# A change to a kernel

A Trainium2 kernel in raw Bass for eight cores. Each change is traced through the code before it is run; then its result is given, and at the end why.

## The inputs

From the reference program:

~~~python
kernel_name = 'mk_adj_resnorm_d1_adj_256_2a7fae'
_drawn_inputs = setup_inputs
def setup_inputs(seed: int = 0):
    np.random.seed(seed)
    _w = jnp.asarray
    def _rec_inputs():
        import jax
        import jax.numpy as jnp
        _gk = jax.random.key(seed)
        x = -0.0005207 + 1.001 * jax.random.normal(jax.random.fold_in(_gk, 1), (8, 2048, 256), jnp.float32)
        _w = (1.0 + jnp.arange(2048, dtype=jnp.float32)) ** -0.5
        _w = _w / _w.mean()
        _pij = jnp.clip(0.0078125 * _w[:, None] * _w[None, :], 0.0, 1.0)
        _a = jax.random.uniform(jax.random.fold_in(_gk, 2), (8, 2048, 2048)) < _pij
        adj = _a.astype(jnp.int32)
        return x, adj
    x, adj = _rec_inputs()
    def _L0_gnn_setup():
        import jax, jax.numpy as jnp
        import numpy as np
        B, N, D = (8, 1024, 256)
        H, HO = (4, 64)
        T = 5
        NEG = -1000000000.0
        EPS = 1e-06
        key = jax.random.key(seed)
        ks = jax.random.split(key, 6)
        nodes_embed = jax.random.normal(ks[0], (B, N, D), dtype=jnp.float32)
        node_adj = jax.random.randint(ks[1], (B, N, N), 0, T + 1)
        W = jax.random.normal(ks[2], (H, D, HO), dtype=jnp.float32) * (1.0 / np.sqrt(D))
        a_src = jax.random.normal(ks[3], (H, T, HO), dtype=jnp.float32) * 0.1
        a_dst = jax.random.normal(ks[4], (H, T, HO), dtype=jnp.float32) * 0.1
        bias = jnp.zeros((H, HO), dtype=jnp.float32)
        ln_gamma = jnp.ones((H, HO), dtype=jnp.float32)
        ln_beta = jnp.zeros((H, HO), dtype=jnp.float32)
        return {'nodes_embed': nodes_embed, 'node_adj': node_adj, 'W': W, 'a_src': a_src, 'a_dst': a_dst, 'bias': bias, 'ln_gamma': ln_gamma, 'ln_beta': ln_beta}
    _L0_gnn_all = _L0_gnn_setup()
    _L0_gnn_in = {k: v for k, v in _L0_gnn_all.items() if k in ('W', 'a_src', 'a_dst', 'bias', 'ln_gamma', 'ln_beta', )}
    del _L0_gnn_all
    return {
        "x": x,
        "adj": adj,
        "L0_gnn_W": _L0_gnn_in["W"],
        "L0_gnn_a_src": _L0_gnn_in["a_src"],
        "L0_gnn_a_dst": _L0_gnn_in["a_dst"],
        "L0_gnn_bias": _L0_gnn_in["bias"],
        "L0_gnn_ln_gamma": _L0_gnn_in["ln_gamma"],
        "L0_gnn_ln_beta": _L0_gnn_in["ln_beta"],
    }
def setup_inputs(seed=0):
    import zlib
    import numpy as np
    out = dict(_drawn_inputs(seed))
    spreads = {'L0_gnn_bias': (0.0, 0.1), 'L0_gnn_ln_gamma': (1.0, 0.2), 'L0_gnn_ln_beta': (0.0, 0.1)}
    factors = {}
    for name, (base, spread) in spreads.items():
        noise = np.random.default_rng([zlib.crc32(name.encode()), seed]).standard_normal(out[name].shape)
        drawn = base * np.exp(spread * noise) if base else spread * noise
        out[name] = jnp.asarray(drawn.astype(out[name].dtype))
    for name, factor in factors.items():
        out[name] = (out[name] * factor).astype(out[name].dtype)
    return out
~~~

## The kernel

This version passes the check below. Parts that the changes do not touch are left out, as marked.

~~~python
import numpy as np
from contextlib import ExitStack
import concourse.bass as bass
from concourse import mybir
F32 = mybir.dt.float32
F16 = mybir.dt.float16
BF16 = mybir.dt.bfloat16
F8 = mybir.dt.float8e4
U32 = mybir.dt.uint32
I32 = mybir.dt.int32
ALU = mybir.AluOpType
ACT = mybir.ActivationFunctionType
AX = mybir.AxisListType
CORES = 8
P = 128
EDGE4 = 0x38383838
NOT_EDGE4 = 0xC7C7C7C7
BIG = 2.0 ** 100
# ... lines 19 to 25 left out
SPAN_LIMIT = 11.0
LOW_LIMIT = 60.0
SIZE_LIMIT = 1e6
# ... lines 29 to 40 stand in the diff
    def rebase(self, base):
        self.base, self.n = base, 0
    def chain(self, eng, ins):
        ins.then_inc(self.sem, 1)
        self.n += 1
        eng.wait_ge(self.sem, self.base + self.n)
def wait(eng, sem, value):
# ... lines 48 to 57 stand in the diff
    TILES = N // P
    Q = TILES // 4
    HALF = N // HALVES
    HT = HALF // P
    UNITS = HALVES * H
    E1 = HO + 1
    SC = 2 * H
    WE = D + SC
    assert (N, D, H, HO) == (2048, 256, 4, 64) and TILES * SC == P
    TAIL = [(0, 4), (4, 4)]
    ctx = ExitStack()
    with ctx:
        def sb(name, shape, dt=F32):
            return ctx.enter_context(nc.sbuf_tensor(name, shape, dt))
        def sem(name):
            return ctx.enter_context(nc.semaphore(name))
        Mt = sb("Mt", [P, HALVES, Q, HALF, 4], F8)
        Gm = sb("Gm", [P, MASK_SLOTS, HALF, 4], F8)
# ... lines 76 to 81 stand in the diff
        xr = xT[:].rearrange("p q k i -> p (q k i)").rearrange("p (t d) -> p t d", d=D)
        low = sb("low", [P, HT, E1])
# ... lines 84 to 90 stand in the diff
        dd = sb("dd", [P, H, TILES])
        sm = sb("sm", [P, H, TILES])
        hf = sb("hf", [P, H, E1])
        hpart = sb("hpart", [P, H, E1], BF16)
        hs = sb("hs", [P, H, E1], BF16)
        gammaB = sb("gammaB", [P, D])
        betaB = sb("betaB", [P, D])
        biasB = sb("biasB", [P, D])
# ... lines 99 to 103 left out
        pm = sb("pm", [P, 2 * SC])
        mx = sb("mx", [2 * SC, 1])
        mmb = sb("mmb", [P, 2 * SC])
        rd = sb("rd", [P, HT])
        st = sb("st", [P, HT * 2, 6])
        lnT = sb("lnT", [P, 3, HT * 2])
# ... lines 110 to 116 stand in the diff
        rs2 = sb("rs2", [P, HT])
        rst = sb("rst", [P, HT])
        rsh = sb("rsh", [P, HT])
# ... lines 120 to 123 left out
        xpart = sb("xpart", [P, KB, Q])
# ... lines 125 to 129 left out
        acc = ctx.enter_context(nc.psum_tensor("acc", [P, 8, 512], F32))
        tiles = acc[:].rearrange("p b (t e) -> p (b t) e", t=2)
        SPREAD, MISC = 4, 6
# ... lines 133 to 149 stand in the diff
        sB_set = sem("sB_set")
        s_full = sem("s_full")
        s_out = sem("s_out")
# ... lines 153 to 169 left out
        x_prep = sem("x_prep")
        u_done = sem("u_done")
        v_cmp = sem("v_cmp")
        gl_done = sem("gl_done")
# ... lines 174 to 178 left out
        res = sem("res")
        var2 = sem("var2")
# ... lines 181 to 183 left out
        vart = sem("vart")
# ... lines 185 to 193 left out
        def edge_words(m):
            return Mt[:, m // Q, m % Q].rearrange("p i c -> p (i c)").bitcast(U32)
        def mask_words(t, k):
            return t[:, k % MASK_SLOTS].rearrange("p i c -> p (i c)").bitcast(U32)
        def rows_of(t):
            return t[0].rearrange("(t p) d -> p t d", p=P)
        cmp_count = [sum(sum(c > 0 for c in DVE_SHARE[m]) for m in range(n)) for n in range(UNITS + 1)]
        ln_index = {(half, h0): half * 2 + i for half in range(HALVES) for i, (h0, _) in enumerate(LN_HEADS[half])}
# ... lines 202 to 207 stand in the diff
            for j in range(2, Q):
                sp.dma_start(xT[:, j], x_cols[j]).then_inc(x_in[j], 16)
            sp.wait_ge(rows_set, 1)
# ... lines 211 to 213 left out
            def load_scores(n):
                half, h = n // H, n % H
# ... lines 216 to 218 left out
                src = flat[h, 0:1, half * HALF:(half + 1) * HALF]
# ... lines 220 to 222 left out
            for dst, src in ((biasB, bias), (gammaB, gamma), (betaB, beta)):
                sp.dma_start(dst[:], src.rearrange("(o h) e -> o (h e)", o=1).to_broadcast([P, D])).then_inc(const_in, 16)
            sp.wait_ge(h_full, TILES)
            sp.wait_ge(sB_full, 4)
            sp.wait_ge(x_summed, Q)
            for half in range(HALVES):
                sp.dma_start(xr[:, half * HT:(half + 1) * HT, :], rows_of(x)[:, half * HT:(half + 1) * HT, :]
                             ).then_inc(xr_in[half], 16)
            for n in range(H, UNITS):
                load_scores(n)
            def store(ready, value, t0, nt):
                sp.wait_ge(ready, value)
                sp.dma_start(rows_of(out)[:, t0:t0 + nt, :], xr[:, t0:t0 + nt, :]).then_inc(y_out, 16)
            store(y_done, 1, 0, HT)
# ... lines 237 to 252 stand in the diff
            pool.wait_ge(made, 1)
            def load_edges(m):
                pool.dma_start(Mt[:, m // Q, m % Q], adj_cols[m]).then_inc(adj_in[m], 16)
# ... lines 256 to 263 stand in the diff
                return G.tensor_tensor(lo, t, hi, ALU.subtract)
            def residual_in(half):
                pool.wait_ge(xr_in[half], 16)
                for t in range(half * HT, (half + 1) * HT, 2):
                    v = xr[:, t:t + 2, :]
                    chain(G.tensor_tensor(v, v, betaB[:].unsqueeze(1).to_broadcast([P, 2, D]), ALU.add))
            def head_apply(half, h0):
                nh, index = dict(LN_HEADS[half])[h0], ln_index[half, h0]
# ... lines 272 to 274 left out
                for h in range(h0, h0 + nh):
                    each = lambda t: t[:, index, h - h0:k:nh].unsqueeze(2).to_broadcast(shape)
                    v = hx[:, half * HT:(half + 1) * HT, h, 0:HO]
                    y = xr[:, half * HT:(half + 1) * HT, h * HO:(h + 1) * HO]
                    chain(G.tensor_tensor(v, v, each(lnM), ALU.subtract))
                    chain(G.tensor_tensor(v, v, each(rs1), ALU.mult))
                    chain(G.tensor_tensor(v, v, gammaB[:, h * HO:(h + 1) * HO].unsqueeze(1).to_broadcast(shape), ALU.mult))
                    last = G.tensor_tensor(y, y, v, ALU.add)
                    if h < h0 + nh - 1:
                        chain(last)
                last.then_inc(res, 1)
# ... lines 286 to 289 left out
            for q in range(Q):
                pool.wait_ge(h_out, FEATURE_ORDER.index(4 * q + 3) + 1)
                chain(operands(0, 0, 4 * q, 4))
                operands(0, 1, 4 * q, 4).then_inc(x_prep0, 1)
                pool.wait_ge(x_prep0, q + 1)
            load_edges(7)
# ... lines 296 to 302 stand in the diff
            residual_in(1)
            head_apply(0, 0)
            head_apply(0, 2)
# ... lines 306 to 308 left out
        def _(act):
            act.dma_start(wc[:], w_cols).then_inc(w_in, 16)
            def sum_features(j):
                act.wait_ge(x_in[j], 16)
                junk = Gm[:, j].rearrange("p i c -> p (i c)").bitcast(F32).rearrange("p (k i) -> p k i", k=KB)
                for kb in range(KB):
                    last = nc.scalar.activation(junk[:, kb], xT[:, j, kb, :], ACT.Copy,
                                                accum_out=xpart[:, kb, j:j + 1])
                last.then_inc(x_summed, 1)
            def compare(n, q):
# ... lines 319 to 326 left out
                wait(act, gl_done, k - 3)
                for c in range(4 - DVE_SHARE[n][q]):
                    last = nc.scalar.activation(Us[q][:, :, c], sB[:, h, :], ACT.Relu,
                                                bias=dpos[:, h, 4 * q + c:4 * q + c + 1], scale=BIG, saturate=False)
                last.then_inc(u_done, 1)
            def deviation(src, dst, src_sem, dst_sem, value, eps):
                act.wait_ge(src_sem, value)
                nc.scalar.activation(dst, src, ACT.Sqrt, bias=eps[:, 0:1], scale=1.0).then_inc(dst_sem, 1)
            def head_deviation(half, h0):
                index, k = ln_index[half, h0], HT * dict(LN_HEADS[half])[h0]
                deviation(lnV[:, index, 0:k], rs1[:, index, 0:k], var1, std1, index + 1, epsH)
            def normalise(half, t0, nt, rs, value):
                act.wait_ge(nm_done, value)
                for t in range(t0, t0 + nt):
                    v = xr[:, half * HT + t, :]
                    last = nc.scalar.activation(v, v, ACT.Identity, bias=nmr[:, half, t:t + 1], scale=rs[:, t:t + 1])
# ... lines 343 to 345 left out
            for j in range(Q):
                sum_features(j)
            for n in range(UNITS):
                for q in range(Q):
# ... lines 350 to 352 left out
                        for dst, src, scale in ((Bx[:, 0], dd[:], 1.0), (Bx[:, 1], dd[:], SLOPE), (rowf[:], sm[:], SLOPE - 1.0)):
                            nc.scalar.activation(dst, src, ACT.Exp, scale=scale).then_inc(exp_done, 1)
                    if (n, q) == (4, 0):
# ... lines 356 to 364 stand in the diff
                deviation(mvh[:, t0:t0 + nt, 1], rsh[:, t0:t0 + nt], varh, stdh, g + 1, epsH)
                deviation(mvt[:, t0:t0 + nt, 1], rst[:, t0:t0 + nt], vart, stdt, g + 1, epsO)
                if g == 0:
# ... lines 368 to 382 stand in the diff
            def spread_scores(h, c):
                pe.wait_ge(x_in[c], 16)
                for kb in range(KB):
                    w = We[:, kb, D + 2 * h:D + 2 * h + 1].to_broadcast([P, P])
                    last = nc.tensor.matmul(acc[:, SPREAD + c, :], w, xT[:, c, kb, :], start=(kb == 0), stop=(kb == KB - 1))
                last.then_inc(sB_full, 1)
            def scores(q):
                pe.wait_ge(x_in[q], 16)
                for c in range(4):
                    for kb in range(KB):
                        last = nc.tensor.matmul(acc[:, MISC + q % 2, c * SC:(c + 1) * SC], xT[:, q, kb, c * P:(c + 1) * P],
                                                We[:, kb, D:WE], start=(kb == 0), stop=(kb == KB - 1))
                last.then_inc(s_full, 1)
            def project(i):
                t = FEATURE_ORDER[i]
                cols = WE if t >= HT else D
                wait(pe, h_out, i - 3)
                pe.wait_ge(x_in[t // 4], 16)
                for kb in range(KB):
                    last = nc.tensor.matmul(acc[:, i % 4, 0:cols], xT[:, t // 4, kb, t % 4 * P:(t % 4 + 1) * P],
                                            We[:, kb, 0:cols], start=(kb == 0), stop=(kb == KB - 1))
# ... lines 404 to 413 left out
            nc.tensor.transpose(acc[0:2 * SC, MISC, 0:P], pm[:], ident[:]).then_inc(pm_turned, 1)
            nc.tensor.transpose(acc[:, MISC + 1, 0:P], sd[:].rearrange("p h s t -> p (h s t)"), ident[:]).then_inc(sd_turned, 1)
# ... lines 416 to 428 left out
            for kb in range(KB):
                last = nc.tensor.matmul(acc[:, MISC + 1, 0:D], xtot[:, kb:kb + 1].to_broadcast([P, P]), We[:, kb, 0:D],
                                        start=(kb == 0), stop=(kb == KB - 1))
            last.then_inc(mean_full, 1)
            pe.wait_ge(h_out, TILES)
            def sums(n, q):
                h, k = n % H, 4 * n + q
                pe.wait_ge(gl_done, k + 1)
                if n == 0:
                    pe.wait_ge(x_prep0, q + 1)
                elif n < H and q % 2 == 0:
                    pe.wait_ge(x_prep, 2 * (n - 1) + q // 2 + 1)
# ... lines 441 to 446 left out
                for t in range(HT):
                    to = tiles[:, 8 * (n % 2) + t]
                    for c in range(4):
# ... lines 450 to 455 stand in the diff
                                         skip_group_check=True)
                        last = nc.tensor.matmul(to[:, E1:2 * E1], lower, v[:, 3 * E1:4 * E1], start=False,
                                                stop=(q == Q - 1 and c == 3), skip_group_check=True)
                    if q == Q - 1:
                        last = nc.tensor.matmul(to[:, 0:E1], ones[:], hs[:, h, :], start=False, stop=True, skip_group_check=True)
                    if t % 4 == 3:
                        last.then_inc(used, 1)
            for n in range(UNITS):
                for q in range(Q):
# ... lines 465 to 467 left out
            nc.tensor.matmul(acc[0:1, 0, 0:1], guard[:, 0:1], guard[:, 1:2], start=True, stop=True).then_inc(flag_sum, 1)
        @block.vector
        def _(dve):
# ... lines 471 to 473 left out
            def chain(ins):
                vs.chain(dve, ins)
            def take_scores(q):
                dve.wait_ge(s_full, q + 1)
                src = acc[:, MISC + q % 2, 0:4 * SC].rearrange("p (t h s) -> p h s t", t=4, h=H)
                V.tensor_scalar(sd[:, :, :, 4 * q:4 * q + 4], src, QUANTUM, QUANTUM, ALU.add, ALU.subtract).then_inc(s_out, 1)
                dve.wait_ge(s_out, q + 1)
                positions(q)
            def take_spread(h):
                for c in range(2):
                    dve.wait_ge(sB_full, 2 * h + c + 1)
                    V.tensor_scalar(sB[:, h, 512 * c:512 * (c + 1)], acc[:, SPREAD + c, :], QUANTUM, QUANTUM,
                                    ALU.add, ALU.subtract).then_inc(sB_set, 1)
            def positions(q):
                V.tensor_scalar(dpos[:, :, 4 * q:4 * q + 4], sd[:, :, 1, 4 * q:4 * q + 4], BIG, None, ALU.mult).then_inc(d_done, 1)
            def take_features(i):
                t = FEATURE_ORDER[i]
                dve.wait_ge(h_full, i + 1)
                last = V.tensor_copy(hx[:, t, :, 0:HO], acc[:, i % 4, 0:D].rearrange("p (h e) -> p h e", h=H))
                if t >= HT:
                    last = V.tensor_scalar(sd[:, :, :, t], acc[:, i % 4, D:WE].rearrange("p (h s) -> p h s", s=2), QUANTUM, QUANTUM,
                                           ALU.add, ALU.subtract)
                last.then_inc(h_out, 1)
            def compare(n, q):
                h = n % H
                if DVE_SHARE[n][q] == 0:
# ... lines 500 to 504 left out
                for c in range(4 - DVE_SHARE[n][q], 4):
# ... lines 506 to 509 left out
            def masks(n, q):
                m, k = n // H * Q + q, 4 * n + q
                if n % H == 0:
                    dve.wait_ge(adj_in[m], 16)
                wait(dve, v_cmp, compares[0])
# ... lines 515 to 521 stand in the diff
                chain(V.tensor_tensor(seen[:], edge_words(0) if m == 1 else seen[:], edge_words(m), ALU.bitwise_or))
            def evacuate(n, t0, nt):
                half, h = n // H, n % H
                a = tiles[:, 8 * (n % 2) + t0:8 * (n % 2) + t0 + nt]
                factors = rowf[:, h, half * HT + t0:half * HT + t0 + nt].unsqueeze(2).to_broadcast([P, nt, E1])
                w = low[:, t0:t0 + nt]
                dve.wait_ge(used, 8 * n + 6 + (t0 + nt) // 4)
                chain(V.tensor_tensor(w, a[:, :, E1:2 * E1], factors, ALU.mult))
                chain(V.tensor_tensor(a[:, :, 0:E1], a[:, :, 0:E1], w, ALU.add))
            def finish(n, t0, nt):
                half, h = n // H, n % H
                a = tiles[:, 8 * (n % 2) + t0:8 * (n % 2) + t0 + nt]
                v, r = a[:, :, 0:HO], rd[:, t0:t0 + nt]
                chain(V.reciprocal(r, a[:, :, HO]))
                chain(V.tensor_tensor(v, v, r.unsqueeze(2).to_broadcast([P, nt, HO]), ALU.mult))
                chain(V.tensor_tensor(v, v, biasB[:, h * HO:(h + 1) * HO].unsqueeze(1).to_broadcast([P, nt, HO]), ALU.add))
                dst = hx[:, half * HT + t0:half * HT + t0 + nt, h, 0:HO]
                last = V.scalar_tensor_tensor(dst, v, 0.0, dst, ALU.max, ALU.add)
# ... lines 540 to 549 left out
            def head_stats(half, h0):
                nh, index = dict(LN_HEADS[half])[h0], ln_index[half, h0]
                k = HT * nh
                for i in range(k):
                    last = V.bn_stats(st[:, i, :], hx[:, half * HT + i // nh, h0 + i % nh, 0:HO])
                chain(last)
                V.tensor_tensor(lnT[:, 0, 0:k], st[:, 0:k, 1], st[:, 0:k, 4], ALU.subtract)
                V.tensor_tensor(lnT[:, 1, 0:k], st[:, 0:k, 2], st[:, 0:k, 5], ALU.add)
                chain(V.tensor_tensor(lnT[:, 2, 0:k], st[:, 0:k, 1], st[:, 0:k, 4], ALU.add))
                V.tensor_scalar(lnM[:, index, 0:k], lnT[:, 2, 0:k], 0.5, None, ALU.mult)
                chain(V.tensor_tensor(lnT[:, 0, 0:k], lnT[:, 0, 0:k], lnT[:, 0, 0:k], ALU.mult))
                chain(V.scalar_tensor_tensor(lnT[:, 1, 0:k], lnT[:, 0, 0:k], HO / 4.0, lnT[:, 1, 0:k], ALU.mult, ALU.add))
                V.tensor_scalar(lnV[:, index, 0:k], lnT[:, 1, 0:k], 1.0 / HO, None, ALU.mult).then_inc(var1, 1)
            def head_factors(half, h0):
# ... lines 564 to 575 stand in the diff
                dve.wait_ge(std_sem, value)
                r = rs[:, t0:t0 + nt]
                chain(V.reciprocal(r, r))
                V.scalar_tensor_tensor(nmr[:, half, t0:t0 + nt], m[:, t0:t0 + nt, 0], -1.0, r, ALU.mult, ALU.mult
                                       ).then_inc(nm_done, 1)
            def largest(i, t0, nt):
                V.tensor_reduce(guard[:, 12 + i:13 + i], hx[:, t0:t0 + nt, :, 0:HO], AX.XYZ, ALU.max, apply_absolute_value=True)
            def mean_parts():
                dve.wait_ge(mean_full, 1)
                dve.wait_ge(made, 1)
                V.tensor_scalar(place[:, 0:1], ident[:, 1:2], ident[:, 2:3], -1.0, ALU.add, ALU.mult)
                V.tensor_scalar(place[:, 1:2], ident[:, 2:3], -1.0, None, ALU.mult)
                V.tensor_tensor(place[:, 2:3], ident[:, 0:1], ident[:, 1:2], ALU.add)
                chain(V.tensor_scalar(hf[:, :, 0:HO], acc[:, MISC + 1, 0:D].rearrange("p (h e) -> p h e", h=H), TINY, None, ALU.mult))
                V.tensor_tensor(place[:, 2:3], place[:, 2:3], ident[:, 2:3], ALU.add)
                chain(V.tensor_copy(hpart[:], hf[:]))
                chain(V.scalar_tensor_tensor(hf[:], hpart[:], place[:, 0:1], hf[:], ALU.mult, ALU.add))
                chain(V.tensor_copy(hpart[:], hf[:]))
                chain(V.scalar_tensor_tensor(hf[:], hpart[:], place[:, 1:2], hf[:], ALU.mult, ALU.add))
                V.tensor_scalar(hs[:], hf[:], place[:, 2:3], None, ALU.mult).then_inc(hs_done, 1)
            def score_guard():
                V.tensor_tensor(guard[:, 4:8], mmb[:, 1:SC:2], mmb[:, SC + 1:2 * SC:2], ALU.add)
                chain(V.tensor_tensor(guard[:, 8:12], mmb[:, SC:2 * SC:2], mmb[:, 1:SC:2], ALU.subtract))
# ... lines 599 to 605 left out
            def edge_guard():
                chain(V.tensor_scalar(seen[:], seen[:], NOT_EDGE4, None, ALU.bitwise_and))
                chain(V.tensor_reduce(guard[:, 3:4], seen[:], AX.X, ALU.max))
# ... lines 609 to 616 stand in the diff
            V.memset(hx[:, :, :, HO:E1], 1.0)
            V.memset(hf[:, :, HO:E1], N * TINY)
            V.memset(guard[:], 1.0).then_inc(dset, 1)
            dve.wait_ge(dset, 1)
            dve.wait_ge(ws_full, 1)
            V.tensor_copy(We[:, :, D:WE], acc[:, MISC, 0:KB * SC].rearrange("p (k c) -> p k c", k=KB)).then_inc(ws_done, 1)
            take_spread(0)
            take_scores(0)
            take_scores(1)
            for i in range(4):
# ... lines 627 to 629 left out
            dve.wait_ge(x_summed, Q)
            V.tensor_reduce(xtot[:], xpart[:], AX.X, ALU.add).then_inc(xtot_done, 1)
# ... lines 632 to 640 left out
            V.tensor_reduce(pm[:, 0:SC], view, AX.X, ALU.max)
            V.tensor_reduce(pm[:, SC:2 * SC], view, AX.X, ALU.min, negate=True).then_inc(pm_done, 1)
            take_features(8)
            dve.wait_ge(pm_turned, 1)
            V.tensor_reduce(mx[:], acc[0:2 * SC, MISC, 0:P], AX.X, ALU.max).then_inc(mx_done, 1)
            dve.wait_ge(sd_turned, 1)
            V.tensor_copy(rowsS[:], acc[:, MISC + 1, 0:P]).then_inc(rows_set, 1)
# ... lines 648 to 650 left out
            top = mmb[:, 1:SC:2].unsqueeze(2).to_broadcast([P, H, TILES])
            V.tensor_tensor(dd[:], sd[:, :, 1, :], top, ALU.subtract)
            V.tensor_tensor(sm[:], sd[:, :, 0, :], top, ALU.add).then_inc(dd_done, 1)
            V.tensor_scalar(dneg[:], sd[:, :, 1, :], -1.0, None, ALU.mult)
# ... lines 655 to 658 left out
            V.tensor_scalar(Bx[:], Bx[:], SCALE, None, ALU.mult).then_inc(bx_done, 1)
# ... lines 660 to 672 left out
            for n in range(1, UNITS):
                compare(n, 0)
                masks(n, 0)
                if n == 1:
# ... lines 677 to 682 stand in the diff
                    unit(n - 1)
                if n == 4:
# ... lines 685 to 690 stand in the diff
                compare(n, 2)
                masks(n, 2)
                if n < 6:
                    unit(n - 1)
# ... lines 695 to 706 stand in the diff
                    head_stats(0, n - 2)
                if n == 5:
# ... lines 709 to 716 stand in the diff
                evacuate(n, t0, nt)
                finish(n, t0, nt)
                for t in ts:
                    last = V.bn_stats(st[:, t, :], hx[:, HT + t, h, 0:HO])
                chain(last)
                for t in ts:
                    last = V.bn_aggr(mvh[:, t, :], st[:, t, :])
                last.then_inc(varh, 1)
                dve.wait_ge(varh, g + 1)
                for t in ts:
                    v = hx[:, HT + t, h, 0:HO]
                    last = V.scalar_tensor_tensor(v, v, mvh[:, t, 0:1], g_last, ALU.subtract, ALU.mult)
                chain(last)
                dve.wait_ge(stdh, g + 1)
                chain(V.reciprocal(rsh[:, t0:t0 + nt], rsh[:, t0:t0 + nt]))
                for t in ts:
# ... lines 733 to 740 stand in the diff
                v = xr[:, HT + t, :]
                last = V.tensor_scalar(v, v, rst[:, t:t + 1], nmr[:, 1, t:t + 1], ALU.mult, ALU.add)
                if t % 2 == 1:
# ... lines 744 to 750 stand in the diff
    KB = D // P
    TILES = N // P
    ES = 2 * TY
    SC = H * ES
    ctx = ExitStack()
    with ctx:
        def sb(name, shape, dt=F32):
            return ctx.enter_context(nc.sbuf_tensor("g_" + name, shape, dt))
        def psum(name, shape):
            return ctx.enter_context(nc.psum_tensor("g_" + name, shape, F32))
        def sem(name):
            return ctx.enter_context(nc.semaphore("g_" + name))
        hx = sb("hx", [P, TILES, H, HO])
        ho = sb("ho", [P, TILES, D])
        sc = sb("sc", [P, TILES, SC])
        rows = sb("rows", [SC, N])
        dB = sb("dB", [P, TY, N])
        adjI = sb("adjI", [P, N], I32)
# ... lines 769 to 773 left out
        xin = sb("xin", [P, D])
# ... lines 775 to 778 left out
        aa = sb("aa", [SC, HO])
# ... lines 780 to 791 left out
        mv = sb("mv", [P, 2])
# ... lines 793 to 799 left out
        rows_out, y_out = sem("rows_out"), sem("y_out")
# ... lines 801 to 827 left out
                for r in range(TILES):
                    unit(b * (H * TILES) + (r + h * TILES), h, r)
        block = ctx.enter_context(nc.Block())
# ... lines 831 to 836 stand in the diff
                for h in range(H):
                    for s, a in enumerate((a_src, a_dst)):
                        at = h * ES + s * TY
                        sp.dma_start(aa[at:at + TY, :], a[h]).then_inc(const_in, 16)
                for dst, src in ((gammaB, gamma), (betaB, beta), (biasB, bias)):
                    sp.dma_start(dst[:], src.rearrange("(o h) e -> o (h e)", o=1).to_broadcast([P, D])
                                 ).then_inc(const_in, 16)
                sp.sem_inc(rows_free, 1)
                for b in range(NB):
# ... lines 846 to 851 left out
                    sp.dma_start(rows_d, rows[:]).then_inc(rows_out, 16)
                    sp.wait_ge(rows_out, (b + 1) * 16)
                    sp.sem_inc(rows_free, 1)
                    for h in range(H):
# ... lines 856 to 858 left out
                        for r in range(TILES):
                            sp.wait_ge(adj_taken, b * (H * TILES) + (r + h * TILES) + 1)
                            settled(sp)
                            sp.dma_start(adjI[:], tile_of(adj, b, r)).then_inc(adj_in, 16)
                    for r in range(TILES):
# ... lines 864 to 867 left out
                        sp.wait_ge(y_done, v + 1)
                        settled(sp)
                        sp.dma_start(tile_of(out, b, r), y[:]).then_inc(y_out, 16)
# ... lines 871 to 880 stand in the diff
                nc.gpsimd.affine_select(out=ident[:], in_=ident[:], compare_op=ALU.not_equal, fill=1.0,
                                        base=0, pattern=[[-1, P]], channel_multiplier=1).then_inc(made, 1)
                pool.wait_ge(made, 1)
# ... lines 884 to 888 left out
                    for r in range(TILES):
                        rstd(b * TILES + r, var2_done, rs2_done)
            pool.nop()
# ... lines 892 to 897 stand in the diff
                                         accum_out=den[:, 0:1]).then_inc(p_done, 1)
                    act.wait_ge(pt_full, u + 1)
                    nc.scalar.copy(probT[:], tr[:].rearrange("p b i -> p (b i)")).then_inc(pt_out, 1)
                for b in range(NB):
                    units(b, unit)
            act.nop()
# ... lines 904 to 909 stand in the diff
                for kb in range(KB):
                    for h in range(H):
                        nc.tensor.transpose(tr[0:HO, kb, h * P:(h + 1) * P], Wf[:, kb, h, :], ident[:])
                nc.tensor.transpose(tr[0:HO, KB, 0:SC], aa[:], ident[0:SC, 0:SC]).then_inc(w_turned, 1)
                pe.wait_ge(w_taken, 1)
                for kb in range(KB):
                    for h in range(H):
                        at = kb * SC + h * ES
                        last = nc.tensor.matmul(pr[:, 0, at:at + ES], wT[:, kb, h * P:(h + 1) * P],
# ... lines 919 to 921 left out
                def project(v):
                    pe.wait_ge(x_in, (v + 1) * 16)
                    for kb in range(KB):
                        last = nc.tensor.transpose(tr[:, 0, kb * P:(kb + 1) * P], xin[:, kb * P:(kb + 1) * P], ident[:])
                    last.then_inc(x_turned, 1)
                    pe.wait_ge(xT_done, v + 1)
                    for kb in range(KB):
                        flags = dict(start=(kb == 0), stop=(kb == KB - 1))
                        nc.tensor.matmul(pr[:, 0, 0:D], xT[:, kb], Wf[:, kb].rearrange("p h e -> p (h e)"), **flags)
                    for kb in range(KB):
                        flags = dict(start=(kb == 0), stop=(kb == KB - 1))
                        nc.tensor.matmul(pr[:, 1, 0:SC], xT[:, kb], Ws[:, kb], **flags)
                    for kb in range(KB):
                        flags = dict(start=(kb == 0), stop=(kb == KB - 1))
                        last = nc.tensor.matmul(ao[0:SC, 0:P], Ws[:, kb], xT[:, kb], **flags)
# ... lines 937 to 952 left out
            pe.nop()
        @block.vector
# ... lines 955 to 960 stand in the diff
                V.tensor_copy(aT[:], tr[0:HO, KB, 0:SC])
                V.tensor_copy(wT[:], tr[0:HO, 0:KB, :]).then_inc(w_taken, 1)
                dve.wait_ge(we_full, 1)
                V.tensor_copy(Ws[:], pr[:, 0, 0:KB * SC].rearrange("p (k s) -> p k s", k=KB)).then_inc(we_done, 1)
                def norm(s, t, width, eps, index, var_sem, rs_sem):
                    s.chain(dve, V.bn_stats(st[:], t[:]))
                    settled(dve)
                    s.chain(dve, V.bn_aggr(mv[:], st[:]))
                    V.tensor_scalar(vv[:], mv[:, 1:2], eps, None, ALU.add).then_inc(var_sem, 1)
                    dve.wait_ge(rs_sem, index + 1)
                    s.chain(dve, V.tensor_scalar(t[:], t[:], mv[:, 0:1], rs[:, 0:1], ALU.subtract, ALU.mult))
                def unit(s, u, h, r):
# ... lines 973 to 976 left out
                    for t in range(TY):
                        to = wt if t == 0 else part
                        s.chain(dve, V.tensor_scalar(part[:], dB[:, t, :], es[:, t:t + 1], None, ALU.add))
                        s.chain(dve, V.scalar_tensor_tensor(to[:], adjF[:], t + 1.0, part[:], ALU.is_equal, ALU.mult))
                        if t:
                            s.chain(dve, V.tensor_tensor(wt[:], wt[:], part[:], ALU.add))
                    s.chain(dve, V.scalar_tensor_tensor(wt[:], wt[:], SLOPE, wt[:], ALU.mult, ALU.max))
                    s.chain(dve, V.tensor_scalar(part[:], adjF[:], 0.0, NEG, ALU.is_equal, ALU.mult))
                    s.chain(dve, V.tensor_tensor(wt[:], wt[:], part[:], ALU.add))
# ... lines 986 to 998 left out
                for b in range(NB):
                    dve.wait_ge(rows_free, b + 1)
                    settled(dve)
                    for t in range(TILES):
                        v = b * TILES + t
                        dve.wait_ge(x_turned, v + 2)
                        V.tensor_copy(xT[:], tr[:, 0, 0:D].rearrange("p (k i) -> p k i", k=KB)).then_inc(xT_done, 1)
# ... lines 1006 to 1009 left out
                        V.tensor_copy(rows[:, bass.ds(t * P, P)], ao[0:SC, 0:P]).then_inc(h_taken, 1)
# ... lines 1011 to 1034 left out
def kernel(x, adj, L0_gnn_W, L0_gnn_a_src, L0_gnn_a_dst, L0_gnn_bias, L0_gnn_ln_gamma, L0_gnn_ln_beta):
    import concourse.bacc as bacc
    from concourse.bass_utils import run_bass_kernel_spmd
    x, adj, w, a_src, a_dst = (np.asarray(a) for a in (x, adj, L0_gnn_W, L0_gnn_a_src, L0_gnn_a_dst))
    _, N, D = x.shape
    H, _, HO = w.shape
    KB, HALF = D // P, N // HALVES
    Q = N // (4 * P)
    x_cols = x.reshape(CORES, Q, 512, KB, P).transpose(0, 1, 4, 3, 2)
    adj_cols = adj.reshape(CORES, HALVES, HALF, Q, 4, P).transpose(0, 1, 3, 5, 2, 4).reshape(CORES, HALVES * Q, P, HALF, 4)
# ... lines 1045 to 1055 left out
    res = run_bass_kernel_spmd(nc, maps, core_ids=list(range(CORES)))
    return np.concatenate([res.results[c]["out"] for c in range(CORES)], axis=0)
~~~

## The check

Each version is built for the chip and then run in the instruction-level simulator with its race detector on. The run must end, and the outputs must be finite and agree with the reference within bounds. A version can fail by a data race, a semaphore race, a deadlock, NaN or inf, wrong values, a read of memory that it has not written, or a refusal by the build. The simulator fills memory that was never written with NaN and refuses most reads of bytes that still belong to an earlier tile.

## Change 1, to the kernel above

~~~diff
--- before.py
+++ after.py
@@ -29,12 +29,14 @@
 H_LIMIT = 15.9
 HALVES = 2
 WARM_BEATS = 80
-DVE_SHARE = [(0, 0, 0, 0)] + [(0, 1, 0, 1)] * 7
+DVE_SHARE = [(0, 0, 0, 0)] * 8
+WHOLE_HEADS = (1,)
 FEATURE_ORDER = list(range(8, 16)) + list(range(8))
 MASK_SLOTS = 4
 LN_HEADS = [[(0, 2), (2, 2)], [(0, 2), (2, 1)]]
 UNIT_STEPS = 28
 OUT_STEPS = 4
+FIRST_STORES = 16 * 4
 class Steps:
     def __init__(self, sem):
         self.sem, self.base, self.n = sem, 0, 0
@@ -48,10 +50,10 @@
     if value > 0:
         eng.wait_ge(sem, value)
 def adj_resnorm(nc, x, adj, x_cols, adj_cols, w, w_rows, w_cols, a_cols, a_src, a_dst, bias, gamma, beta, out):
-    with nc.sbuf_tensor("flag", [1, 1], I32) as flag:
-        fast_pass(nc, flag, x, x_cols, adj_cols, w_rows, w_cols, a_cols, bias, gamma, beta, out)
-        general_pass(nc, flag, x, adj, w, a_src, a_dst, bias, gamma, beta, out)
-def fast_pass(nc, flag, x, x_cols, adj_cols, w_rows, w_cols, a_cols, bias, gamma, beta, out):
+    with nc.sbuf_tensor("flag", [1, 1], I32) as flag, nc.semaphore("y_out") as stored:
+        fast_pass(nc, flag, stored, x, x_cols, adj_cols, w_rows, w_cols, a_cols, bias, gamma, beta, out)
+        general_pass(nc, flag, stored, x, adj, w, a_src, a_dst, bias, gamma, beta, out)
+def fast_pass(nc, flag, y_out, x, x_cols, adj_cols, w_rows, w_cols, a_cols, bias, gamma, beta, out):
     _, N, D = x.shape
     H, HO = gamma.shape
     KB = D // P
@@ -76,6 +78,7 @@
         Lm = sb("Lm", [P, MASK_SLOTS, HALF, 4], F8)
         Us = [sb(f"Us{i}", [P, HALF, 4], F8) for i in range(Q)]
         Xh = [sb(f"Xh{i}", [P, TILES, 4 * E1], F16) for i in range(H)]
+        Xw = {h: sb(f"Xw{h}", [P, TILES, 2 * E1], F16) for h in WHOLE_HEADS}
         sB = sb("sB", [P, H, HALF])
         hx = sb("hx", [P, TILES, H, E1])
         xT = sb("xT", [P, Q, KB, 512])
@@ -84,7 +87,7 @@
         Tt = sb("Tt", [P, TILES // 2, E1])
         We = sb("We", [P, KB, WE])
         wc = sb("wc", [P, H // 2, D])
-        ac = sb("ac", [P, H // 2, 4])
+        ac = sb("ac", [P, H // 2, 2])
         ones = sb("ones", [P, P], BF16)
         ident = sb("ident", [P, P])
         rowsS = sb("rowsS", [P, P])
@@ -110,7 +113,7 @@
         lnM = sb("lnM", [P, 4, HT * 2])
         lnV = sb("lnV", [P, 4, HT * 2])
         rs1 = sb("rs1", [P, 4, HT * 2])
-        st2 = sb("st2", [P, HT, 6])
+        st2 = sb("st2", [P, HT, 12])
         mv = sb("mv", [P, HT, 2])
         mvt = sb("mvt", [P, HT, 2])
         mvh = sb("mvh", [P, HT, 2])
@@ -133,17 +136,15 @@
         rows_d = nc.dram_tensor("score_rows", [P, P], F32).ap()
         w_in = sem("w_in")
         we_in = sem("we_in")
-        a_in = sem("a_in")
         const_in = sem("const_in")
         x_in = [sem(f"x_in{j}") for j in range(Q)]
         adj_in = [sem(f"adj_in{m}") for m in range(HALVES * Q)]
         rows_out = sem("rows_out")
         sB_in = [sem(f"sB_in{n}") for n in range(UNITS)]
         xr_in = [sem(f"xr_in{i}") for i in range(HALVES)]
-        y_out = sem("y_out")
         made = sem("made")
         dset = sem("dset")
-        ac_clear = sem("ac_clear")
+        ones_set = sem("ones_set")
         ws_full = sem("ws_full")
         ws_done = sem("ws_done")
         sB_full = sem("sB_full")
@@ -202,6 +203,7 @@
         block = ctx.enter_context(nc.Block())
         @block.sync
         def _(sp):
+            sp.dma_start(ac[:], a_cols.rearrange("i e g s -> (i e) g s")).then_inc(w_in, 16)
             for j in range(2):
                 sp.dma_start(xT[:, j], x_cols[j]).then_inc(x_in[j], 16)
             sp.dma_start(We[:, :, 0:D], w_rows).then_inc(we_in, 16)
@@ -237,16 +239,12 @@
             store(y_done, 2, HT, 4)
             store(y_last, 1, HT + 4, 2)
             store(y_last, 2, HT + 6, 2)
-            sp.wait_ge(y_out, 16 * 4)
         @block.gpsimd
         def _(pool):
             ps = Steps(p_step)
             G = nc.gpsimd
             def chain(ins):
                 ps.chain(pool, ins)
-            pool.wait_ge(ac_clear, 1)
-            for i in range(2):
-                pool.dma_start(ac[i * HO:(i + 1) * HO, :, 2 * i:2 * i + 2], a_cols[i]).then_inc(a_in, 16)
             chain(G.memset(ident[:], 0.0))
             G.affine_select(out=ident[:], in_=ident[:], compare_op=ALU.not_equal, fill=1.0,
                             base=0, pattern=[[-1, P]], channel_multiplier=1).then_inc(made, 1)
@@ -256,8 +254,12 @@
             def operands(h, j, t0, nt):
                 ts = slice(t0, t0 + nt)
                 t = Tt[:, 0:nt]
-                hi = Xh[h][:, ts, 2 * E1 * j:2 * E1 * j + E1]
-                lo = Xh[h][:, ts, 2 * E1 * j + E1:2 * E1 * (j + 1)]
+                if h not in WHOLE_HEADS:
+                    hi, lo = Xh[h][:, ts, 2 * E1 * j:2 * E1 * j + E1], Xh[h][:, ts, 2 * E1 * j + E1:2 * E1 * (j + 1)]
+                elif j == 0:
+                    hi, lo = Xh[h][:, ts, 0:E1], Xh[h][:, ts, 2 * E1:3 * E1]
+                else:
+                    hi, lo = Xw[h][:, ts, 0:E1], Xw[h][:, ts, E1:2 * E1]
                 factors = Bx[:, j, h, ts].unsqueeze(2).to_broadcast([P, nt, E1])
                 chain(G.tensor_tensor(t, hx[:, ts, h, :], factors, ALU.mult))
                 chain(G.tensor_scalar(hi, t, 1.0, 0.0, ALU.mult, ALU.add))
@@ -296,7 +298,13 @@
             for h in range(1, H):
                 for g in range(2):
                     chain(operands(h, 0, 8 * g, 8))
-                    operands(h, 1, 8 * g, 8).then_inc(x_prep, 1)
+                    last = operands(h, 1, 8 * g, 8)
+                    if h in WHOLE_HEADS:
+                        chain(last)
+                        ts = slice(8 * g, 8 * g + 8)
+                        last = G.tensor_scalar(Xh[h][:, ts].rearrange("p t (s j e) -> p t s j e", s=2, j=2)[:, :, :, 1],
+                                               Xw[h][:, ts].rearrange("p t (s e) -> p t s e", s=2), -1.0, 0.0, ALU.mult, ALU.add)
+                    last.then_inc(x_prep, 1)
                     pool.wait_ge(x_prep, 2 * (h - 1) + g + 1)
             pool.wait_ge(const_in, 16 * 3)
             residual_in(0)
@@ -356,9 +364,10 @@
                         head_deviation(0, 0)
                     if (n, q) == (6, 0):
                         head_deviation(0, 2)
-                    if (n, q) == (7, 1):
+                    if (n, q) == (7, 0):
                         head_deviation(1, 0)
-            head_deviation(1, 2)
+                    if (n, q) == (7, 2):
+                        head_deviation(1, 2)
             deviation(mv[:, :, 1], rs2[:], var2, std2, 1, epsO)
             normalise(0, 0, HT, rs2, 1)
             for g, (t0, nt) in enumerate(TAIL):
@@ -368,15 +377,14 @@
                     normalise(1, t0, nt, rst, 2)
         @block.tensor
         def _(pe):
-            pe.wait_ge(ac_clear, 1)
+            pe.wait_ge(ones_set, 1)
             for _ in range(WARM_BEATS):
                 nc.tensor.matmul(acc[:, MISC + 1, 0:P], ones[:], ones[:], start=True, stop=True)
-            pe.wait_ge(w_in, 16)
-            pe.wait_ge(a_in, 32)
+            pe.wait_ge(w_in, 32)
             for kb in range(KB):
-                for g in range(H // 2):
-                    at = SC * kb + 4 * g
-                    last = nc.tensor.matmul(acc[:, MISC, at:at + 4], wc[:, g, kb * P:(kb + 1) * P], ac[:, g, :],
+                for h in range(H):
+                    at, rows = SC * kb + 2 * h, slice(h % 2 * HO, (h % 2 + 1) * HO)
+                    last = nc.tensor.matmul(acc[:, MISC, at:at + 2], wc[rows, h // 2, kb * P:(kb + 1) * P], ac[rows, h // 2, :],
                                             start=True, stop=True)
             last.then_inc(ws_full, 1)
             pe.wait_ge(ws_done, 1)
@@ -450,6 +458,15 @@
                         upper, lower = (m[:, k % MASK_SLOTS, t * P:(t + 1) * P, c] for m in (Gm, Lm))
                         v = Xh[h][:, 4 * q + c]
                         first = q == 0 and c == 0 and t % 2 == 0
+                        if h in WHOLE_HEADS:
+                            edges, w = Mt[:, n // H, q, t * P:(t + 1) * P, c], Xw[h][:, 4 * q + c]
+                            nc.tensor.matmul(to[:, 0:2 * E1], upper, v[:, 0:2 * E1], start=first, stop=False, skip_group_check=True)
+                            nc.tensor.matmul(to[:, 0:2 * E1], upper, v[:, 2 * E1:4 * E1], start=False, stop=False,
+                                             skip_group_check=True)
+                            nc.tensor.matmul(to[:, E1:2 * E1], edges, w[:, 0:E1], start=False, stop=False, skip_group_check=True)
+                            last = nc.tensor.matmul(to[:, E1:2 * E1], edges, w[:, E1:2 * E1], start=False,
+                                                    stop=(q == Q - 1 and c == 3), skip_group_check=True)
+                            continue
                         nc.tensor.matmul(to[:, 0:E1], upper, v[:, 0:E1], start=first, stop=False, skip_group_check=True)
                         nc.tensor.matmul(to[:, 0:E1], upper, v[:, E1:2 * E1], start=False, stop=False, skip_group_check=True)
                         nc.tensor.matmul(to[:, E1:2 * E1], lower, v[:, 2 * E1:3 * E1], start=False, stop=False,
@@ -515,7 +532,10 @@
                 wait(dve, used, 2 * (k - MASK_SLOTS) + 2)
                 dve.wait_ge(u_done, k + 1)
                 u = Us[q][:].rearrange("p i c -> p (i c)").bitcast(U32)
-                V.tensor_tensor(mask_words(Gm, k), u, edge_words(m), ALU.bitwise_and)
+                last = V.tensor_tensor(mask_words(Gm, k), u, edge_words(m), ALU.bitwise_and)
+                if n % H in WHOLE_HEADS:
+                    last.then_inc(gl_done, 1)
+                    return
                 V.scalar_tensor_tensor(mask_words(Lm, k), u, 0xFFFFFFFF, edge_words(m), ALU.bitwise_xor,
                                        ALU.bitwise_and).then_inc(gl_done, 1)
             def look(m):
@@ -564,12 +584,13 @@
                 index, k = ln_index[half, h0], HT * dict(LN_HEADS[half])[h0]
                 dve.wait_ge(std1, index + 1)
                 V.reciprocal(rs1[:, index, 0:k], rs1[:, index, 0:k]).then_inc(ln1, 1)
-            def out_stats(half, t0, nt, m, var_sem, value):
+            def out_stats(half, t0, nt, i, cols):
                 for t in range(t0, t0 + nt):
-                    last = V.bn_stats(st2[:, t, :], xr[:, half * HT + t, :])
+                    last = V.bn_stats(st2[:, t, 6 * i:6 * i + 6], xr[:, half * HT + t, cols])
                 chain(last)
+            def out_variance(t0, nt, parts, m, var_sem, value):
                 for t in range(t0, t0 + nt):
-                    last = V.bn_aggr(m[:, t, :], st2[:, t, :])
+                    last = V.bn_aggr(m[:, t, :], st2[:, t, 0:6 * parts])
                 last.then_inc(var_sem, 1)
                 dve.wait_ge(var_sem, value)
             def out_factors(half, t0, nt, m, rs, std_sem, value):
@@ -609,8 +630,7 @@
                 chain(V.tensor_scalar(guard[:, 3:4], guard[:, 3:4], 0.0, None, ALU.is_gt))
                 chain(V.tensor_reduce(guard[:, 0:1], viol[:], AX.X, ALU.max))
                 V.tensor_tensor(guard[:, 0:1], guard[:, 0:1], guard[:, 3:4], ALU.max).then_inc(flag_in, 1)
-            V.memset(ones[:], 1.0)
-            V.memset(ac[:], 0.0).then_inc(ac_clear, 1)
+            V.memset(ones[:], 1.0).then_inc(ones_set, 1)
             V.memset(viol[:], 0.0)
             V.memset(epsH[:], EPS_HEAD)
             V.memset(epsO[:], EPS_OUT)
@@ -677,6 +697,11 @@
                     look(3)
                 if n == 2:
                     score_guard()
+                if n == 7:
+                    head_factors(1, 0)
+                    dve.wait_ge(res, 2)
+                    out_stats(0, 0, HT, 0, slice(0, D))
+                    out_variance(0, HT, 1, mv, var2, 1)
                 compare(n, 1)
                 masks(n, 1)
                 if n >= 6:
@@ -685,6 +710,7 @@
                     look(4)
                     head_factors(0, 0)
                 if n == 6:
+                    head_stats(1, 0)
                     head_factors(0, 2)
                 if n == 7:
                     head_stats(1, 2)
@@ -695,12 +721,8 @@
                 if n == 4:
                     look(5)
                     look(6)
-                if n == 6:
-                    head_stats(1, 0)
                 if n == 7:
-                    head_factors(1, 0)
-                    dve.wait_ge(res, 2)
-                    out_stats(0, 0, HT, mv, var2, 1)
+                    head_factors(1, 2)
                 compare(n, 3)
                 masks(n, 3)
                 if n in (2, 4):
@@ -709,8 +731,9 @@
                     look(7)
                     edge_guard()
             n, h = UNITS - 1, H - 1
-            head_factors(1, 2)
             out_factors(0, 0, HT, mv, rs2, std2, 1)
+            dve.wait_ge(res, 4)
+            out_stats(1, 0, HT, 0, slice(0, h * HO))
             g_last = gammaB[:, h * HO:(h + 1) * HO]
             for g, (t0, nt) in enumerate(TAIL):
                 ts = range(t0, t0 + nt)
@@ -733,8 +756,8 @@
                     y = xr[:, HT + t, h * HO:(h + 1) * HO]
                     last = V.scalar_tensor_tensor(y, hx[:, HT + t, h, 0:HO], rsh[:, t:t + 1], y, ALU.mult, ALU.add)
                 chain(last)
-                dve.wait_ge(res, 4)
-                out_stats(1, t0, nt, mvt, vart, g + 1)
+                out_stats(1, t0, nt, 1, slice(h * HO, D))
+                out_variance(t0, nt, 2, mvt, vart, g + 1)
                 out_factors(1, t0, nt, mvt, rst, stdt, g + 1)
             dve.wait_ge(nm_done, 1 + len(TAIL))
             for t in ts:
@@ -744,7 +767,7 @@
                     last.then_inc(y_last, 1)
             dve.wait_ge(flag_sum, 1)
             V.tensor_copy(flag[:], acc[0:1, 0, 0:1]).then_inc(flag_set, 1)
-def general_pass(nc, flag, x, adj, w, a_src, a_dst, bias, gamma, beta, out):
+def general_pass(nc, flag, stored, x, adj, w, a_src, a_dst, bias, gamma, beta, out):
     NB, N, D = x.shape
     H, _, HO = w.shape
     TY = a_src.shape[1]
@@ -831,6 +854,7 @@
         @block.sync
         def _(sp):
             with sp.If(sp.value_load(flag[0:1, 0:1]) != 0):
+                sp.wait_ge(stored, FIRST_STORES)
                 for kb in range(KB):
                     sp.dma_start(Wf[:, kb], w[:, kb * P:(kb + 1) * P, :].rearrange("h p e -> p h e")
                                  ).then_inc(const_in, 16)
@@ -871,10 +895,12 @@
                         sp.wait_ge(y_out, (v + 1) * 16)
                         settled(sp)
                 sp.wait_ge(y_out, NB * TILES * 16)
+            sp.wait_ge(stored, FIRST_STORES)
             sp.nop()
         @block.gpsimd
         def _(pool):
             with pool.If(pool.value_load(flag[0:1, 0:1]) != 0):
+                pool.wait_ge(stored, FIRST_STORES)
                 nc.gpsimd.memset(ident[:], 0.0)
                 nc.gpsimd.memset(mhalf[:], -0.5).then_inc(start_step, 1)
                 pool.wait_ge(start_step, 1)
@@ -892,6 +918,7 @@
         @block.scalar
         def _(act):
             with act.If(act.value_load(flag[0:1, 0:1]) != 0):
+                act.wait_ge(stored, FIRST_STORES)
                 def unit(u, h, r):
                     act.wait_ge(w_done, u + 2)
                     nc.scalar.activation(prob[:], wt[:], ACT.Exp, bias=nmax[:, 0:1], scale=1.0,
@@ -904,6 +931,7 @@
         @block.tensor
         def _(pe):
             with pe.If(pe.value_load(flag[0:1, 0:1]) != 0):
+                pe.wait_ge(stored, FIRST_STORES)
                 pe.sem_inc(x_turned, 1)
                 pe.wait_ge(made, 1)
                 pe.wait_ge(const_in, 16 * (KB + 2 * H + 3))
@@ -955,6 +983,7 @@
         def _(dve):
             V = nc.vector
             with dve.If(dve.value_load(flag[0:1, 0:1]) != 0):
+                dve.wait_ge(stored, FIRST_STORES)
                 for s in (h_taken, w_done, adj_taken):
                     dve.sem_inc(s, 1)
                 dve.wait_ge(w_turned, 1)
~~~

### Trace

1. Hunks in order.
 - Constants: `DVE_SHARE` all zero, `WHOLE_HEADS = (1,)`, `FIRST_STORES = 64`.
 - `y_out` is made outside both passes and handed on as `stored`.
 - New `Xw[1]` [P,16,130] F16; `ac` shrinks to [P,2,2]; `st2` grows to [P,8,12].
 - `a_in` and `ac_clear` go, `ones_set` comes; SP loads `ac` under `w_in`; the SP tail wait goes.
 - Pool `operands` gets a second layout for head 1 and an extra negation before `x_prep`.
 - ACT `head_deviation(1,0)` and `(1,2)` move into unit 7.
 - PE forms the score weights per head, from 64 rows each, into bank MISC = 6.
 - PE `sums` and DVE `masks` get a head 1 path that reads `Mt`.
 - DVE output statistics split into `out_stats` and `out_variance`, and move.
 - `general_pass` waits on `stored` on every engine.

2. `y_out`. Four `store` calls add 16 each: 16, 32, 48, 64. `FIRST_STORES` is 64, so the wait needs all four. Can the second pass overwrite `xr` while a store still reads it? Each engine's first act inside its `If` is `wait_ge(stored, FIRST_STORES)`, and SP waits again after the `If`. The second pass's own semaphores carry the prefix "g_", so the names differ. Closed.

3. Space. `Xw` adds 16*130*2 = 4160 bytes per partition and `st2` adds 8*6*4 = 192. The large printed tensors (Mt 32768, Gm, Lm, Us, sB, xT 16384 each, Xh 33280, hx 16640) come to 164608, far below the roughly 208 KiB usable. The left-out tensors are not summed, but the growth is small.

4. `ac` load. The old code copied `a_cols[i]` into [64,2,2], so `a_cols` is [2,64,2,2] in order i,e,g,s, and "(i e) g s" fills all 128 partitions. Does anything stay unwritten without the memset? The whole of `ac[:]` is the destination. `w_in` gets 16 from ACT's `wc` and 16 from SP's `ac`; PE waits for 32, which needs both in full. The warm-up reads only `ones`, whose memset raises `ones_set`. Closed.

5. Score weights, values. For kb = 0: h=0 writes columns 0:2 from rows 0:64 with g=0; h=1 writes 2:4 from rows 64:128 with g=0; h=2 writes 4:6 from rows 0:64 with g=1; h=3 writes 6:8 from rows 64:128. kb = 1 gives 8:16. The old column was 8kb+4g+2i+s with h = 2g+i, which is the same column. Each output has `start=True, stop=True` and its own columns; clearing bits loses no data. The arithmetic is right.

6. Score weights, array position. The stationary operand is `wc[rows, ...]` and the moving one `ac[rows, ...]`, starting at partition 0 for even h and 64 for odd h. The row tile follows the operands' start partition, so the eight matmuls alternate between row tiles 0 and 64. Every one writes all 128 partitions of `acc[:, MISC, ...]`, one bank. Does anything order h=0 against h=1? The loop has no wait; only the final matmul carries `then_inc(ws_full, 1)`. Is queue order enough? The Trainium skill's PSUM page says different row tiles may not access one PSUM bank at the same time, that software must synchronise them, and that such writes gave error 1004 at four or more columns and silently wrong sums at one or two. These outputs have two columns. Disjoint columns do not help, because the rule is per bank and quadrant. The old code used all 128 rows with a zero-padded `ac`, hence a single row tile. This suspicion does not close: a PSUM bank conflict stands in the first real matmuls of the kernel.

7. Head 1 operands. Pool writes hi0 at 0:65, lo0 at 130:195, and hi1, lo1 in `Xw`. The view "(s j e)" at j=1 is 65:130 and 195:260, which receive -hi1 and -lo1. `chain(last)` orders `Xw` before the negation reads it, and the increment of `x_prep` sits on the negation. Both SBUF operands are legal for Pool.

8. Head 1 sums. PE adds upper*[X0, -X1] over 0:130, then edges*X1 over 65:130, so the second part is (edges-upper)*X1 = lower*X1. The first matmul at t even clears the bank and t odd then overwrites clear columns. `continue` belongs to the c loop, so the `ones` matmul and the `used` increments at t level remain. `Mt` parts are loaded once each, and `gl_done` follows DVE's `adj_in` wait. Cancellation leaves an fp32 rounding of positive-edge terms; scaled by `rowf` these lie below the matching X0 terms, since the exponent falls by 0.8(d+s) if SLOPE is 0.2. Closed.

9. `masks` for head 1 increments `gl_done` once and returns; `Lm` is neither written nor read there. With zero shares `compares[0]` needs no increment, as far as the printed lines show; ACT then makes all four `Us` columns. The lines of `compare` are left out.

10. Moved statistics. In n=6 DVE runs `unit(5)`, then `head_stats(1,0)` (var1=3). ACT waits for 3 in the block for (7,0), after the left-out lines of that trip. In n=7 DVE runs `masks(7,0)`, `head_factors(1,0)`, `masks(7,1)`, `unit(6)`, `head_stats(1,2)` (var1=4), `masks(7,2)`, `head_factors(1,2)`. Does ACT's wait for 4 at (7,2) block `masks(7,2)`? The last `if` directly precedes the end of the loop, so `compare(7,2)` is issued before it. No cycle. `res` reaches 2 from half 0's applications, which depend on factors from n=6.

11. Tail. `res` 4 covers columns 0:192 of half 1; head 3's columns are written by DVE and chained before the second `out_stats`. `st2` 0:6 from half 0 is read before `var2` fires, and DVE waits for it before overwriting. `bn_aggr` then merges groups of 192 and 64 elements; each six-value record holds counts, so the merge can be weighted, though the Trainium skill does not give the `bn_aggr` rule. A smaller risk of wrong values remains.

12. Ranking. Step 6 comes first in time and has no ordering line; step 11 is only possible. The forecast is a PSUM bank conflict between row tiles 0 and 64 in bank 6, with the remaining doubt being whether the checker models concurrent row tiles.

Verdict before the run: it fails with a data race (chance of passing: 38 in 100).

### Result

The version failed with a data race.

~~~text
PsumBankConflict: PSUM bank conflict (core 0): PE WRITE(acc) and the earlier PE WRITE(acc) both use PSUM bank 6, partitions 0-31, and nothing orders them: the earlier instruction is PE instruction #81 and engine PE is only synchronized with PE instructions through #0. PSUM collision: two Tensor Engine matmuls from different row tiles (stationary operands at SBUF partitions 0 and 64, tiling mode 64x128) write the same PSUM bank quadrant (partitions 0-127 and 0-127) without ordering. The PE array runs different row tiles of one tiling mode concurrently; on trn2 this is NRT error 1004 (PSUM_COLLISION) at 4 or more fp32 columns per matmul and silently wrong sums at 1-2 columns.
Prior Instruction I-613 :  PE Matmult wait:S[w_in]>=32 out=[dt.float32@acc_set+3072:[[4096, 128], [1, 2]]] in=[dt.float32@ac_set:[[4, 64], [1, 2]], dt.float32@wc_set:[[512, 64], [1, 128]]] start_tensor_calc=True stop_tensor_calc=True tile_size=(64, 128) tile_position=(0, 0) 
Current Instruction I-614 :  PE Matmult out=[dt.float32@acc_set+3074:[[4096, 128], [1, 2]]] in=[dt.float32@ac_set+256:[[4, 64], [1, 2]], dt.float32@wc_set+32768:[[512, 64], [1, 128]]] start_tensor_calc=True stop_tensor_calc=True tile_size=(64, 128) tile_position=(64, 0) 
~~~

## Trying a fix

Step 6 found this fault. PE #81 is I-613, head 0 from `rows` 0:64; I-614 is head 1 from rows 64:128. Both write bank 6, two columns each, without a wait. A repair can order the row tiles; one `ws_full` wait between even and odd heads does.

~~~diff
--- before.py
+++ after.py
@@ -382,10 +382,13 @@
                 nc.tensor.matmul(acc[:, MISC + 1, 0:P], ones[:], ones[:], start=True, stop=True)
             pe.wait_ge(w_in, 32)
-            for kb in range(KB):
-                for h in range(H):
-                    at, rows = SC * kb + 2 * h, slice(h % 2 * HO, (h % 2 + 1) * HO)
-                    last = nc.tensor.matmul(acc[:, MISC, at:at + 2], wc[rows, h // 2, kb * P:(kb + 1) * P], ac[rows, h // 2, :],
-                                            start=True, stop=True)
-            last.then_inc(ws_full, 1)
+            for i in range(2):
+                wait(pe, ws_full, i)
+                rows = slice(i * HO, (i + 1) * HO)
+                for kb in range(KB):
+                    for g in range(H // 2):
+                        at = SC * kb + 4 * g + 2 * i
+                        last = nc.tensor.matmul(acc[:, MISC, at:at + 2], wc[rows, g, kb * P:(kb + 1) * P], ac[rows, g, :],
+                                                start=True, stop=True)
+                last.then_inc(ws_full, 1)
             pe.wait_ge(ws_done, 1)
             def spread_scores(h, c):
@@ -639,5 +642,5 @@
             V.memset(guard[:], 1.0).then_inc(dset, 1)
             dve.wait_ge(dset, 1)
-            dve.wait_ge(ws_full, 1)
+            dve.wait_ge(ws_full, 2)
             V.tensor_copy(We[:, :, D:WE], acc[:, MISC, 0:KB * SC].rearrange("p (k c) -> p k c", k=KB)).then_inc(ws_done, 1)
             take_spread(0)
~~~

The four matmuls of row tile 0 finish before the four of row tile 64 start, and each group stays in one tile. Columns and operands are unchanged. `ws_full` now ends at 2, so DVE waits for 2 before it copies; a left-out user of that count would be a risk. No space is added. The race report may have hidden a later fault: the merge of 192 and 64 columns in `bn_aggr`, or the moved head statistics. A pass is likelier than not. Chance of passing: 77 in 100.

The patched version passed the check.

The run confirms that the message is gone and that nothing printed or left out needed `ws_full` to stop at 1; the patched version was not run on a chip. The wait cures the fault: all even heads complete before an odd head starts. It gives up only the overlap of the two row tiles, which writing the odd heads to another bank could have kept, with a second copy on DVE; ordering the row tiles was therefore not the only possible repair. The rest of the change stays.

## Why change 1 failed

The rule that decides the case is on the Trainium skill's PSUM page: different row tiles may not access one PSUM bank at the same time, and software must order them. Queue order is not enough, and disjoint columns do not help. Before the change, the zero padding of `ac` protected these lines: every matmul used all 128 rows, hence one row tile, and the zero rows kept the heads apart. A chip would be harmed: the page measures silently wrong sums at one or two columns, and these outputs have two.

The trace in hindsight. The forecast was right, and step 6 decided it; step 5's column arithmetic also holds. One detail of step 1 is false: `head_deviation(1, 0)` does not move into unit 7, since the old code already ran it at `(7, 1)`; it only moves to `(7, 0)`, and nothing in the forecast turns on it. Step 8's "0.8(d+s)" assumes a SLOPE of 0.2, whose definition is left out, so the rounding argument is partly a guess. Steps 9 and 10 rest on left-out lines of `compare` and of the ACT loop. If the output checked is the fast pass's, step 11's doubt about merging groups of 192 and 64 is closed in the simulator, since the patched version keeps `out_stats` and `out_variance` unchanged and passes, and the same run supports steps 7, 8 and 10. Step 2's waits inside the `If` are tested only if the flag was set, which is not shown. Step 12's doubt whether the checker models concurrent row tiles is settled by the message.

To carry over. When a zero-padded contraction is replaced by matmuls on partition slices, compare the start partitions of the operands: matmuls from different row tiles of one tiling mode that write the same 32-partition quadrant of one PSUM bank need ordering even when their columns are disjoint.
